# A change to a kernel

A Trainium2 kernel in raw Bass. Each change is traced through the code before it is run; then its result is given, and at the end why.

## The inputs

From the reference program:

~~~python
kernel_name = 'mk_cond_resid_d4_seqx_r4_e2dbf8'
~~~

The reference program's inputs, by name, type and shape:

~~~text
x: float32 [64, 64, 512]
itok_B_1_198: int32 [64]
itok_Bx257_0_4111: int32 [64, 257]
itok_B_37_3939: int32 [64]
itok_B_0_15: int32 [64]
itok_B_0_6: int32 [64]
L0_cond_weights: float32 [200, 64, 64]
L1_cond_Wq: float32 [512, 512]
L1_cond_Wk: float32 [256, 512]
L1_cond_Wv: float32 [256, 512]
L1_cond_Wo: float32 [512, 512]
L1_cond_q_norm_scale: float32 [64]
L1_cond_k_norm_scale: float32 [64]
L1_cond_k_blocks: float32 [4112, 4, 16, 64]
L1_cond_v_blocks: float32 [4112, 4, 16, 64]
L2_cond_W: float32 [16, 512, 512]
L2_cond_b: float32 [16, 512]
L3_cond_W: float32 [512, 512]
L3_cond_A: float32 [8, 16, 512]
L3_cond_Bm: float32 [8, 512, 16]
L3_cond_scalings: float32 [8]
~~~

## The kernel

This version passes the check below. Parts that the changes do not touch are left out, as marked.

~~~python
from contextlib import ExitStack
import concourse.bass as bass
from concourse import mybir
F32 = mybir.dt.float32
I32 = mybir.dt.int32
F32R = mybir.dt.float32r
BF16 = mybir.dt.bfloat16
ALU = mybir.AluOpType
ACT = mybir.ActivationFunctionType
AXX = mybir.AxisListType.X
NB, T, D = 64, 64, 512
PAIRS = NB // 2
P = 128
KC = D // P
H, G, HD = 8, 4, 64
GP = G // 2
BLOCK, NBLK, NPOOL = 16, 257, 4112
# ... lines 18 to 20 left out
SLOTS = 21
SPAN = SLOTS * BLOCK
CH = SPAN // 3
NCH = 3
WSLOTS = 5
NW = NB * WSLOTS
SLOT_MAX = NBLK - SLOTS
RUNS, WRUNS = NBLK - SLOTS + 1, NBLK - WSLOTS + 1
MSPLIT = 512 // (2 * BLOCK)
A_MAX = (NBLK * BLOCK - T) - BLOCK * SLOT_MAX
MASKW = SPAN + A_MAX
# ... lines 32 to 38 left out
SPLACE = NB * SLOTS // 3
SPER = SLOTS // 3
SHIFTW = CH + (SPER - 1) * BLOCK
# ... lines 42 to 45 left out
class Pair:
    def __init__(self, i, par):
        self.i, self.par, self.n = i, par, i * 2 + par
    def move(self, by):
        return Pair(self.i + (self.par + by) // 2, (self.par + by) % 2)
def at(tile, per_tile, i):
    return tile * per_tile + (i + 1)
def wait(eng, sem, value):
    if isinstance(value, int) and value <= 0:
        return
    eng.wait_ge(sem, value)
def wait_all(eng, passed, *pairs):
    for sem, value in pairs:
        wait(eng, sem, value)
    eng.sem_inc(passed, 1)
# ... lines 61 to 65 left out
def build(nc, t, out):
    ctx = ExitStack()
    with ctx:
        def sb(name, shape, dt=F32):
            return ctx.enter_context(nc.sbuf_tensor(name, shape, dt))
        def sem(name):
            return ctx.enter_context(nc.semaphore(name))
        bank = [ctx.enter_context(nc.psum_tensor(f"bank{i}", [P, 512], F32)) for i in range(8)]
        x1_d = nc.dram_tensor("x1_scratch", [PAIRS, P, D], F32).ap()
        qt_d = nc.dram_tensor("qt_scratch", [PAIRS, P, D], F32).ap()
        kv_d = nc.dram_tensor("kv_scratch", [NB * T, KVW], F32).ap()
        tab_d = nc.dram_tensor("tab_scratch", [NB, SLOTS], F32).ap()
        tabw_d = nc.dram_tensor("tabw_scratch", [NB, WSLOTS], F32).ap()
        x_v = t["x"].rearrange("(n p) f -> n p f", p=P)
        kvd_v = kv_d.rearrange("(n p) f -> n p f", p=P)
        out_v = out.rearrange("(n p) f -> n p f", p=P)
        w0_v = t["w0"].rearrange("(s c) d -> s c d", c=T)
        w2_v = t["w2"].rearrange("(e p) f -> e p f", p=P)
        b2_v = t["b2"].unsqueeze(1).to_broadcast([E, T, D])
        ident = sb("ident", [P, P])
        mask = sb("mask", [P, MASKW])
        pm = sb("pm", [P, 1], I32)
        pmf = sb("pmf", [P, 1])
        idxT = sb("idxT", [CH, 2 * NCH, NB], I32)
        moff = sb("moff", [1, NB], I32)
        eid = sb("eid", [1, NB], I32)
        adapt = sb("adapt", [P, NB])
# ... lines 93 to 98 stand in the diff
        def late(tile, which):
            a, n = {"wo": (0, D), "w3": (KC * D, D), "a": (2 * KC * D, P), "b": (2 * KC * D + KC * P, D)}[which]
            k = 1 if which == "b" else KC
            return tile[:, a:a + k * n].rearrange("p (k n) -> p k n", k=k)
        s_const = sem("const_ready")
        s_small = sem("small_in")
        s_tabg = sem("page_numbers_in")
        s_posin = sem("positions_in")
        s_pass_pool = sem("pool_passed")
        s_pass_dve = sem("dve_passed")
        s_prep = sem("prep_step")
        s_wqkv = [sem(f"wqkv_in{k}") for k in range(KC)]
        s_wlate = sem("late_weights_in")
        s_tabout = sem("tables_out")
        s_tabin = sem("tables_back")
        s_cnt = sem("counts_ready")
        s_lw = sem("writers_ready")
        s_placed = sem("writers_placed")
        s_idx = sem("indices_ready")
# ... lines 118 to 123 left out
        s_wlh = sem("late_high")
        s_wl = sem("late_split")
# ... lines 126 to 134 left out
        s_xt = sem("x1t_ready")
        s_qps = sem("q_done")
        s_kvps = sem("kv_done")
        s_qe = sem("q_copied")
        s_kve = sem("kv_copied")
        s_var = sem("variance_ready")
        s_sd = sem("deviation_ready")
        s_rope = sem("rope_step")
        s_qr = sem("rotated_ready")
        s_kr = sem("keys_rotated")
        s_krl = sem("last_keys_rotated")
        s_qtp = sem("q_turned")
        s_qt = sem("qt_ready")
        s_x1o = sem("x1_out")
        s_qto = sem("qt_out")
        s_kvo = sem("kv_out")
# ... lines 151 to 156 stand in the diff
                return pa.enter_context(nc.sbuf_tensor(name, shape, dt))
            wlr = sa("wlr", [P, NWL])
            wqkv = wlr[:, 0:KC * 1024].rearrange("p (k n) -> p k n", k=KC)
            wqh = sa("wqh", [P, KC, 1024], F32R)
            wql = sa("wql", [P, KC, 1024], F32R)
            bd = sa("bd", [P, P])
            X = sa("X", [P, D])
            X1 = sa("X1", [P, D])
            XTH = sa("XTH", [P, KC, P], F32R)
            XTL = sa("XTL", [P, KC, P], F32R)
            QK = sa("QK", [P, H + G, HD])
            SQ = sa("SQ", [P, H + G, HD])
            RT = sa("RT", [P, H + G, HD])
            SW = sa("SW", [P, H + G, HD])
            KVR = sa("KVR", [P, KVW])
            QR = sa("QR", [P, H, HD])
# ... lines 173 to 177 left out
            tab1 = sa("tab1", [P, 2, PAIRS, HD])
            tab2 = sa("tab2", [P, 2, PAIRS, HD])
# ... lines 180 to 182 left out
            kvb = sa("kvb", [P, PAIRS], I32)
            cond = sa("cond", [1, NB], I32)
            pos = sa("pos", [P, PAIRS])
            trig = sa("trig", [P, 5, PAIRS, HD // 2])
            ang, tr, trk = trig[:, 0], trig[:, 1:3], trig[:, 3:5]
            kvi = sa("kvi", [NB, 1], I32)
            kvf = sa("kvf", [NB, 1])
            ti = sa("ti", [NB, 1], I32)
            si = sa("si", [NB, 1], I32)
            slot0 = sa("slot0", [NB, 1])
            slotw = sa("slotw", [NB, 1])
            rw = sa("rw", [NB, 1])
            kri = sa("kri", [1, NB], I32)
            krf = sa("krf", [1, NB])
            kr2 = sa("kr2", [1, NB], I32)
            kr3 = sa("kr3", [1, NB])
            i257 = sa("i257", [NB, NW], I32)
            f257 = sa("f257", [NB, NW])
            i80i = sa("i80i", [NB, WSLOTS * BLOCK], I32)
            u80 = sa("u80", [NB, WSLOTS * BLOCK])
# ... lines 203 to 210 stand in the diff
            mxi = sa("mxi", [NB, WSLOTS], I32)
            mxf = sa("mxf", [NB, WSLOTS])
            row21 = sa("row21", [NB, 1], I32)
# ... lines 214 to 220 stand in the diff
            mr = [shared[:, i * NB * SLOTS:(i + 1) * NB * SLOTS] for i in range(WSLOTS - 1)] + [mr_last[:, :]]
            tab21 = sa("tab21", [NB, SLOTS])
            tab5 = sa("tab5", [NB, WSLOTS])
            flat = trig[0:NB, :, :, :].rearrange("p a b c -> p (a b c)")
            phys = flat[:, 0:SPAN].rearrange("p (m u) -> p m u", u=BLOCK)
            none, some = (trig[0:CH, 3 + i, :, :].rearrange("p b c -> p (b c)")[:, 0:NCH * NB] for i in range(2))
            ew, twb = wlr[0:NB, 0:NW], wlr[0:NB, NW:2 * NW]
            trb = wlr[0:NB, 2 * NW:2 * NW + NB * SLOTS].rearrange("p (b s) -> p b s", s=SLOTS)
            adi = sa("adi", [P, NB], I32)
            adf = sa("adf", [P, NB])
            pni = sa("pni", [P, 1], I32)
            pns = sa("pns", [P, 1], I32)
# ... lines 233 to 239 stand in the diff
                for cut in cuts:
                    if cut + 1 - begin <= 2:
                        for p in range(begin, cut + 1):
                            body(p)
                    else:
                        with eng.Fori(begin, cut + 1) as p:
                            body(p)
                    begin = cut + 1
                    if cut in between:
                        between[cut]()
            def has_pair(q):
                return not isinstance(q, int) or 0 <= q < PAIRS
            def in_turn(*parts):
                def run():
                    for part in parts:
# ... lines 255 to 257 left out
            def is_last(p):
                return isinstance(p, int) and p == PAIRS - 1
            PREP = {}
            @block.vector
            def _(dve):
# ... lines 263 to 297 left out
                rest = angles(EARLY, PAIRS)
# ... lines 299 to 307 left out
                def indices():
# ... lines 309 to 323 left out
                    step(v.scalar_tensor_tensor(rw[:, :], slotw[:, :], -float(BLOCK), kvf[:, :], ALU.mult, ALU.add))
                    yield
                    step(v.scalar_tensor_tensor(krf[:, :], kr3[:, :], float(BLOCK), krf[:, :], ALU.mult, ALU.subtract))
                    yield
                    step(v.tensor_scalar(moff[:, :], krf[:, :], float(A_MAX), None, ALU.add))
                    yield
                    step(v.tensor_copy(f257[:, :], i257[:, :]))
                    step(v.tensor_copy(shift[:, :], shiftf[:, :]))
# ... lines 332 to 344 left out
                    step(v.scalar_tensor_tensor(v80[:, :], u80[:, :], float(T), v80[:, :], ALU.is_lt, ALU.mult))
# ... lines 346 to 348 left out
                    step(v.tensor_copy(v80b[:, :], v80[:, :]))
                    yield
                    by_slot = v80[:, :].rearrange("p (a b) -> p a b", a=WSLOTS)
                    step(v.tensor_scalar(c80[:, :, 0, :], by_slot, pmf[0:NB, 0:1], None, ALU.mult))
                    yield
                    step(v.scalar_tensor_tensor(c80[:, :, 1, :], u80[:, :].rearrange("p (a b) -> p a b", a=WSLOTS),
# ... lines 355 to 361 left out
                    for i in range(WSLOTS):
# ... lines 363 to 367 left out
                    for i in range(WSLOTS):
# ... lines 369 to 373 left out
                    beaten = bank[5][0:NB, 0:WSLOTS * BLOCK].rearrange("p (a b) -> p a b", a=WSLOTS)
                    for part in range(2):
                        step(v.scalar_tensor_tensor(uc[:, :, part, 0:BLOCK], beaten, 0.0, c80[:, :, part, :],
                                                    ALU.is_equal, ALU.mult), "uc")
                    yield
                    io = f257[:, 0:BLOCK].unsqueeze(1).to_broadcast([NB, SLOTS, BLOCK])
                    step(v.scalar_tensor_tensor(phys[:, :, :], tab21[:, :].unsqueeze(2).to_broadcast([NB, SLOTS, BLOCK]),
                                                float(BLOCK), io, ALU.mult, ALU.add))
                    yield
                    for n_ in range(3):
                        dve.wait_ge(s_lw, n_ + 1)
                        step(v.tensor_copy(parts[:, n_ * SPLACE:(n_ + 1) * SPLACE], bank[5 + n_][0:NB, 0:SPLACE]), "parts")
                    yield
                    dve.wait_ge(s_placed, 1)
                    lw, old = (bank[k][0:CH, 0:NCH * NB] for k in (5, 6))
# ... lines 389 to 391 left out
                    step(v.scalar_tensor_tensor(idxT[:, NCH:2 * NCH, :].rearrange("p c b -> p (c b)"), lw, -1.0, none,
                                                ALU.add, ALU.add))
                    v.tensor_tensor(idxT[:, 0:NCH, :].rearrange("p c b -> p (c b)"), old, some, ALU.add
                                    ).then_inc(s_idx, 1)
# ... lines 396 to 404 left out
                def first(q):
                    dve.wait_ge(s_xin, at(q, 16, 15))
                    dve.wait_ge(s_l0, at(q, 1, 0))
                    wait(dve, s_x1o, 16 * q)
# ... lines 409 to 416 left out
                def rotated(p, a, b, q, which):
                    dst, tab = ((RT, tab1), (SW, tab2))[which - 1]
                    v.tensor_tensor(dst[:, a:b, :], QK[:, a:b, :],
                                    tab[:, q, bass.ds(p, 1), :].to_broadcast([P, b - a, HD]),
# ... lines 421 to 423 left out
                def keys_then_queries(p):
                    hh, done = HD // 2, R * p
                    dve.wait_ge(s_kve, p + 1)
                    dve.wait_ge(s_x1o, 16 * PAIRS)
                    dve.wait_ge(s_xtp, PAIRS)
# ... lines 429 to 462 left out
                def body(p):
# ... lines 464 to 471 left out
                    if has_pair(p + 1) and not (isinstance(p, int) and p == 0):
# ... lines 473 to 518 left out
                def late_low(i):
                    def run():
                        dve.wait_ge(s_wlh, i + 1)
                        part = slice(i * 1024, (i + 1) * 1024)
                        split(wlh[:, part], wll[:, part], wlr[:, part]).then_inc(s_wl, 1)
# ... lines 524 to 527 left out
                between.update({7: more_tables(EARLY, 12), 9: more_tables(12, 16), 12: more_tables(16, 20),
                                13: more_tables(20, 24), 14: more_tables(24, 28), 22: more_tables(28, PAIRS)})
# ... lines 530 to 536 left out
            @block.sync
            def _(sp):
                sp.dma_start(cond[:, :], t["cond"].rearrange("(o b) -> o b", o=1)).then_inc(s_cond, 16)
                sp.dma_start(X[:, :], x_v[0]).then_inc(s_xin, 16)
                def blocks(q):
                    numbers = [sp.value_load(cond[0:1, bass.ds(q * 2 + half, 1)], min_val=0, max_val=S0 - 1)
                               for half in range(2)]
                    wait(sp, s_l0, q)
                    for half, number in enumerate(numbers):
                        part = slice(half * T, (half + 1) * T)
                        sp.dma_start(bd[part, part], w0_v[bass.ds(number, 1)]).then_inc(s_bd, 16)
# ... lines 548 to 550 left out
                sp.dma_start(kvb[0:T, :], t["kv2"][0, :].partition_broadcast(T)).then_inc(s_posin, 16)
                sp.dma_start(kvb[T:P, :], t["kv2"][1, :].partition_broadcast(T)).then_inc(s_posin, 16)
# ... lines 553 to 566 left out
                sp.dma_start(x1_d[0], X1[:, :]).then_inc(s_x1o, 16)
                def store_qt(q):
                    sp.wait_ge(s_qt, at(q, 1, 0))
                    sp.dma_start(qt_d[bass.ds(q, 1)], QT[:, :, :, :].rearrange("p b c t -> p (b c t)")
                                 ).then_inc(s_qto, 16)
                def body(p):
                    if has_pair(p + 2):
                        blocks(p + 2)
                    if has_pair(p + 1):
                        sp.wait_ge(s_x1, at(p + 1, 1, 0))
                        sp.dma_start(x1_d[bass.ds(p + 1, 1)], X1[:, :]).then_inc(s_x1o, 16)
                    if has_pair(p + 2):
                        sp.dma_start(X[:, :], x_v[bass.ds(p + 2, 1)]).then_inc(s_xin, 16)
                    if has_pair(p - 2) and not is_last(p - 1):
                        store_qt(p - 2)
                    if has_pair(p - 1):
# ... lines 583 to 588 left out
                        sp.dma_start(kvd_v[bass.ds(p - 1, 1)], rows[:, :]).then_inc(s_kvo, 16)
                    if is_last(p - 1):
                        store_qt(p - 2)
                def tables_out():
                    sp.wait_ge(s_prep, PREP["tables"])
                    sp.dma_start(tab_d, tab21[:, :]).then_inc(s_tabout, 16)
                    sp.dma_start(tabw_d, tab5[:, :]).then_inc(s_tabout, 16)
                def tables_in():
                    sp.wait_ge(s_tabout, 32)
                    sp.dma_start(twb[:, :], tabw_d.rearrange("b s -> (b s)").partition_broadcast(NB)
                                 ).then_inc(s_tabin, 16)
                    sp.dma_start(trb[:, :, :].rearrange("p b s -> p (b s)"),
                                 tab_d.rearrange("b s -> (b s)").partition_broadcast(NB)).then_inc(s_tabin, 16)
                def late_weights(*loads):
                    def run():
                        sp.wait_ge(s_lw, 3)
# ... lines 605 to 612 stand in the diff
                    24: late_weights((late(wlr, "w3"), t["w3T"].rearrange("(k p) n -> p k n", p=P))),
                    25: late_weights((late(wlr, "a"), t["aT"].rearrange("(k p) n -> p k n", p=P)),
                                     (late(wlr, "b")[:, 0, :], t["bT"]))})
                store_qt(PAIRS - 1)
                sp.wait_ge(s_x1o, 16 * PAIRS)
                sp.wait_ge(s_kvo, 16 * PAIRS)
            @block.gpsimd
            def _(pool):
                made = [0]
                def make(ins):
                    made[0] += 1
                    ins.then_inc(s_const, 1)
                    pool.wait_ge(s_const, made[0])
                def counting(tile, step, base, up):
                    make(nc.gpsimd.iota(tile, pattern=[[step, tile.shape[1]]], base=base, channel_multiplier=up))
                counting(pm[0:T, :], 0, 0, 1)
                counting(pm[T:P, :], 0, 0, 1)
# ... lines 630 to 634 left out
                for tile, step, base, up in ((i257[:, :], 1, 0, 0),
                                             (i80i[:, :], 1, 0, 0), (bco[:, :], 0, 1, T), (mxi[:, :], 1, 0, WSLOTS),
                                             (pni[:, :], 0, 0, 1)):
                    counting(tile, step, base, up)
                make(nc.gpsimd.memset(mask[:, :], 0.0))
                make(nc.gpsimd.memset(uc[:, :, :, :], 0.0))
                make(nc.gpsimd.memset(shiftf[:, :], 0.0))
                for h, value in enumerate((float(T), 1.0)):
                    m = shiftf[2 * BLOCK * h:2 * BLOCK * (h + 1), :]
                    make(nc.gpsimd.affine_select(out=m, in_=m, compare_op=ALU.not_equal, fill=value,
                                                 base=(SPER - 1) * BLOCK, pattern=[[-1, SHIFTW]], channel_multiplier=1))
                for j in range(2):
                    m = mask[T * j:T * (j + 1), :]
                    make(nc.gpsimd.affine_select(out=m, in_=m, compare_op=ALU.is_ge, fill=NEG, base=A_MAX,
                                                 pattern=[[-1, MASKW]], channel_multiplier=1))
                    make(nc.gpsimd.affine_select(out=m, in_=m, compare_op=ALU.is_ge, fill=NEG,
                                                 base=WINDOW - 1 - A_MAX, pattern=[[1, MASKW]],
                                                 channel_multiplier=-1))
                assert made[0] == N_CONST
                def body(p):
# ... lines 655 to 664 left out
                    wait(pool, s_kvo, 16 * p)
# ... lines 666 to 671 left out
                def pages():
                    pool.wait_ge(s_prep, PREP["rows"])
                    for out_, table, rows, runs in ((tabi21, "tab21", row21, RUNS), (tabi5, "tab5", row5, WRUNS)):
                        pool.indirect_dma_start(
                            out=out_[:, :], out_offset=None, in_=t[table],
                            in_offset=bass.IndirectOffsetOnAxis(ap=rows[:, 0:1], axis=0),
                            bounds_check=NB * runs - 1, oob_is_err=False).then_inc(s_tabg, 16)
                def first_rows(b, c):
                    def run():
                        if c == 0:
                            pool.wait_ge(s_idx, 1)
# ... lines 683 to 685 left out
                        a = (b * NCH + c) * KVW
                        pool.indirect_dma_start(
                            out=KVE[:, a:a + KVW], out_offset=None, in_=t["pool"],
                            in_offset=bass.IndirectOffsetOnAxis(ap=idxs_e[:, b, c:c + 1], axis=0),
                            bounds_check=NPOOL * BLOCK - 1, oob_is_err=False).then_inc(s_old_e[b][c], 16)
                    return run
                early = {25: first_rows(0, 0), 26: in_turn(first_rows(0, 1), first_rows(0, 2))}
                early.update({27 + c: first_rows(1, c) for c in range(NCH)})
                bodies(pool, body, {9: pages} | early)
                pool.wait_ge(s_kvo, 16 * PAIRS)
                for c in range(NCH):
                    pool.wait_ge(s_old_e[0][c], 16)
                    pool.indirect_dma_start(
                        out=KVE[:, c * KVW:(c + 1) * KVW], out_offset=None, in_=kv_d,
                        in_offset=bass.IndirectOffsetOnAxis(ap=idxs_e[:, 0, NCH + c:NCH + c + 1], axis=0),
                        bounds_check=NB * T - 1, oob_is_err=False).then_inc(s_new_e[0], 16)
            @block.scalar
            def _(act):
# ... lines 704 to 727 left out
                def keys_then_queries(p):
# ... lines 729 to 733 left out
                    act.wait_ge(s_x1, PAIRS)
# ... lines 735 to 740 left out
                    act.wait_ge(s_qto, 16 * (p - 1))
                    act.wait_ge(s_qtp, p)
                    copy(QT[:, :, :, :].rearrange("p b c t -> p c b t"),
                         bank[4][:, :].rearrange("p (c b t) -> p c b t", c=KC, b=2)).then_inc(s_qt, 1)
                    act.wait_ge(s_var, p + 2)
                    nc.scalar.activation(sd[:, 0:H], var[:, 0:H], ACT.Sqrt).then_inc(s_sd, 1)
                def body(p):
# ... lines 748 to 759 left out
                    if has_pair(p - 1):
                        wait(act, s_qto, 16 * (p - 1))
                        act.wait_ge(s_qtp, at(p - 1, 1, 0))
                        copy(QT[:, :, :, :].rearrange("p b c t -> p c b t"),
                             bank[4][:, :].rearrange("p (c b t) -> p c b t", c=KC, b=2)).then_inc(s_qt, 1)
                    if has_pair(p):
                        act.wait_ge(s_var, at(p, 1, 0))
                        nc.scalar.activation(sd[:, :], var[:, :], ACT.Sqrt).then_inc(s_sd, 1)
                        wait(act, s_kvo, 16 * p)
                        copy(KVR[:, G * HD:KVW], bank[3][:, G * HD:KVW]).then_inc(s_ve, 1)
                bodies(act, body, {6: lambda: sines(2, EARLY, PAIRS)} |
                       {26: in_turn(late_high(0), late_high(1))} | {p: late_high(p - 25) for p in (27, 28, 29)})
            @block.tensor
            def _(pe):
                mm = nc.tensor.matmul
                def counts():
                    pe.wait_ge(s_prep, PREP["later"])
                    for i2 in range(WSLOTS):
                        for i in range(WSLOTS):
                            last = mm(bank[5][0:NB, i2 * BLOCK:(i2 + 1) * BLOCK],
                                      later[:, i, :].rearrange("p (b s) -> p b s", s=WSLOTS)[:, :, i2],
                                      v80b[:, i * BLOCK:(i + 1) * BLOCK], start=(i == 0), stop=(i == WSLOTS - 1))
                    last.then_inc(s_cnt, 1)
                def writers():
                    pe.wait_ge(s_prep, PREP["uc"])
                    for n in range(3):
                        for i in range(WSLOTS):
                            last = mm(bank[5 + n][0:NB, 0:SPLACE], uc[:, i, :, :].rearrange("p h u -> p (h u)"),
                                      mr[i][:, n * SPLACE:(n + 1) * SPLACE],
                                      start=(i == 0), stop=(i == WSLOTS - 1))
                        last.then_inc(s_lw, 1)
                def placed():
                    pe.wait_ge(s_prep, PREP["parts"])
                    by = parts[:, :].rearrange("p (b c j) -> p j c b", c=NCH, j=SPER)
                    out_ = bank[5][0:CH, 0:NCH * NB].rearrange("p (c b) -> p c b", c=NCH)
                    for j in range(SPER):
                        at_ = (SPER - 1 - j) * BLOCK
                        mm(out_, shift[:, at_:at_ + CH], by[:, j], start=(j == 0), stop=(j == SPER - 1))
                    flat_ = phys[:, :, :].rearrange("p a b -> p (a b)")
                    for c in range(NCH):
# ... lines 800 to 821 left out
                def body(p):
                    if has_pair(p):
# ... lines 824 to 827 left out
                        for k in range(KC):
                            if isinstance(p, int) and p == 0:
# ... lines 830 to 833 left out
                        if isinstance(p, int) and p in middle:
# ... lines 835 to 841 left out
                    if has_pair(p - 1):
                        pe.wait_ge(s_qr, at(p - 1, 1, 0))
                        wait(pe, s_qt, p - 1)
# ... lines 845 to 848 left out
                        last.then_inc(s_qtp, 1)
                def busy(n):
                    for _ in range(n):
                        mm(bank[6][:, 0:P], ident[:, :], ident[:, :], start=True, stop=True)
                pe.wait_ge(s_const, IDENT_MADE)
                busy(20)
                l0(0)
                busy(4)
                xt(0)
                busy(8)
                bodies(pe, body, {p: lambda: None for p in (18, 19, 20, 21, 22, 23)})
        pb = ExitStack()
        with pb:
            def sbt(name, shape, dt=F32):
                return pb.enter_context(nc.sbuf_tensor(name, shape, dt))
# ... lines 864 to 871 stand in the diff
            PT = [sbt(f"PT{i}", [CH, NCH, P]) for i in range(2)]
            OTH = sbt("OTH", [P, KC, 2, T], F32R)
            OTL = sbt("OTL", [P, KC, 2, T], F32R)
            mx = sbt("mx", [P, 8])
            nb = sbt("nb", [P, 8])
            rs = sbt("rs", [P, 8])
            rinv = sbt("rinv", [P, 8])
            W2 = [[sbt(f"W2{i}{b}", [P, KC * D]) for b in range(2)] for i in range(2)]
            XB1 = sbt("XB1", [P, D])
            XB2 = sbt("XB2", [P, D])
            XB3 = sbt("XB3", [P, D])
            BB = sbt("BB", [P, D])
            XBB = sbt("XBB", [P, D])
            XO = sbt("XO", [P, D])
            XT2 = sbt("XT2", [P, KC, 2, T])
            XTH3 = sbt("XTH3", [P, KC, P], F32R)
            XTL3 = sbt("XTL3", [P, KC, P], F32R)
            XAM = sbt("XAM", [P, 2, T])
# ... lines 890 to 899 stand in the diff
            s_ktp = sem("keys_turned")
            s_kt = sem("kt_ready")
            s_s = sem("scores_done")
            s_mx = sem("max_ready")
            s_m = sem("masked_ready")
            s_e = sem("probs_ready")
            s_ptp = sem("probs_turned")
            s_pt = sem("pt_ready")
            s_pv = sem("pv_done")
            s_rinv = sem("sums_inverted")
            s_pn = sem("probs_normalised")
            s_oth = sem("ot_high")
            s_ot = sem("ot_ready")
            s_o = sem("o_done")
            s_x2 = sem("x2_ready")
            s_x2p = sem("x2_turned")
            s_xt2 = sem("x2t_ready")
            s_bb = sem("bias_rows_in")
            s_xbb = sem("bias_added")
            s_l2 = sem("l2_done")
            s_x3 = sem("x3_ready")
            s_x3p = sem("x3_turned")
            s_xt3h = sem("x3t_high")
            s_xt3 = sem("x3t_ready")
            s_xa = sem("xa_done")
            s_xam = sem("xa_masked")
            s_xah = sem("xa_high")
# ... lines 927 to 933 stand in the diff
                with eng.Fori(2, PAIRS // 2 - 1) as i:
                    body(Pair(i, 0), True, True, True)
                    body(Pair(i, 1), True, True, True)
                for n in range(PAIRS - 2, PAIRS + 2):
                    body(Pair(n // 2, n % 2), n < PAIRS, n <= PAIRS, True)
            def last_dense(p):
                return isinstance(p, int) and p == PAIRS
            def last_pair(pr):
# ... lines 942 to 947 stand in the diff
                    nc.gpsimd.tensor_copy(idxs[k][:, :], idxT[:, :, bass.ds(n, 1)].rearrange("p a o -> p (a o)")
                                          ).then_inc(s_reg[k], 1)
                def body(pr, attention, dense, adapted):
                    if not attention:
                        return
                    p = pr.n
                    def used(b):
                        return 8 * (p - 2) + 4 * (b + 1)
                    def held(b):
                        k = 2 * pr.par + b
                        wait_all(pool, s_pass_pool, (s_pv, used(b)), (s_reg[k], at(pr.i, 1, 0)))
                        for c in range(NCH):
                            pool.indirect_dma_start(
                                out=KV[k][:, c, :], out_offset=None, in_=t["pool"],
                                in_offset=bass.IndirectOffsetOnAxis(ap=idxs[k][:, c:c + 1], axis=0),
                                bounds_check=NPOOL * BLOCK - 1, oob_is_err=False).then_inc(s_old[k][c], 16)
                    def fresh(b):
                        k = 2 * pr.par + b
                        for c in range(NCH):
                            wait_all(pool, s_pass_pool, (s_old[k][c], at(pr.i, 16, 15)))
                            pool.indirect_dma_start(
                                out=KV[k][:, c, :], out_offset=None, in_=kv_d,
                                in_offset=bass.IndirectOffsetOnAxis(ap=idxs[k][:, NCH + c:NCH + c + 1], axis=0),
                                bounds_check=NB * T - 1, oob_is_err=False).then_inc(s_new[k], 16)
                    first = isinstance(p, int) and p == 0
                    if not first:
                        held(0)
                        places(pr, 1)
                        fresh(0)
                        held(1)
                    else:
                        fresh(1)
                    if not last_pair(pr):
                        places(pr.move(1), 0)
                    if not first:
                        fresh(1)
# ... lines 984 to 989 stand in the diff
                                 qt_d[bass.ds(pr.n, 1)]).then_inc(s_qin[pr.par], 16)
                def store(q):
                    sp.wait_ge(s_xo, at(q, 1, 0))
                    sp.dma_start(out_v[bass.ds(q, 1)], XO[:, :]).then_inc(s_ost, 16)
                def windows(pr):
                    for b in range(2):
                        k, n = 2 * pr.par + b, pr.n * 2 + b
# ... lines 997 to 1004 stand in the diff
                        ahead = pr.move(1 + b)
                        if not (isinstance(p, int) and ahead.n >= PAIRS):
                            for c in range(NCH):
                                wait(sp, s_old[2 * ahead.par + 1 - b][c], at(ahead.i, 16, 15))
                    def weights(b):
                        e = sp.value_load(eid[0:1, bass.ds(p * 2 + b, 1)], min_val=0, max_val=E - 1)
                        wait(sp, s_l2, p - 1)
                        landed(b)
                        sp.dma_start(W2[pr.par][b][:, :], w2_v[bass.ds(e, 1)]).then_inc(s_w2in[pr.par][b], 16)
                    def bias_rows():
                        numbers = [sp.value_load(eid[0:1, bass.ds(p * 2 + b, 1)], min_val=0, max_val=E - 1)
                                   for b in range(2)]
                        wait(sp, s_xbb, p)
                        for b, e in enumerate(numbers):
                            sp.dma_start(BB[b * T:(b + 1) * T, :], b2_v[bass.ds(e, 1)]).then_inc(s_bb, 16)
                    if isinstance(p, int) and p == 0:
                        sp.wait_ge(s_new[1], 16 * NCH)
                    if isinstance(p, int) and p == 0:
                        sp.wait_ge(s_qto, 16 * PAIRS)
# ... lines 1024 to 1029 stand in the diff
                        store(p - 2)
                    if not attention:
                        return
                    wait(sp, s_x2, p)
                    sp.dma_start(XB1[:, :], x1_d[bass.ds(p, 1)]).then_inc(s_x1in, 16)
                    bias_rows()
                    weights(1)
                bodies(sp, body)
# ... lines 1038 to 1043 stand in the diff
                    act.wait_ge(s_ktp, at(pr.n, 4, 2 * b + gp))
                    copy(KT[b][:, gp, :], bank[4][:, 0:SPAN]).then_inc(s_kt, 1)
                def exp(p, u):
                    act.wait_ge(s_m, at(p, 8, u))
                    wait(act, s_ptp, p * 8 + u - 1)
                    nc.scalar.activation(PR[u % 2][:, :], SM[u % 2][:, :], ACT.Exp, bias=nb[:, u:u + 1],
                                         scale=SCALE, accum_out=rs[:, u:u + 1]).then_inc(s_e, 1)
                def probs(p, u):
                    act.wait_ge(s_ptp, at(p, 8, u))
                    wait(act, s_pv, p * 8 + u - 1)
                    copy(PT[u % 2][:, :, :].rearrange("p c t -> p (c t)"),
                         bank[2 + u % 2][0:CH, 0:NCH * P]).then_inc(s_pt, 1)
                def heads(p, b):
                    act.wait_ge(s_pv, at(p, 8, 4 * b + 3))
                    wait(act, s_o, p)
                    copy(OTH[:, :, b, :], bank[5][:, 0:256].rearrange("p (c t) -> p c t", c=KC)).then_inc(s_oth, 1)
# ... lines 1060 to 1080 left out
                        act.wait_ge(s_x2p, at(q, 1, 0))
                        copy(XT2[:, :, :, :].rearrange("p k b t -> p (k b t)"), bank[7][:, :]).then_inc(s_xt2, 1)
                    if attention:
                        probs(p, 2)
                        probs(p, 3)
                        keys(pr, 1, 1)
                        exp(p, 4)
                        exp(p, 5)
                        heads(p, 0)
                        probs(p, 4)
                        probs(p, 5)
                        if not last_pair(pr):
                            keys(pr.move(1), 0, 0)
                        exp(p, 6)
                        exp(p, 7)
                keys(Pair(0, 0), 0, 0)
# ... lines 1097 to 1102 stand in the diff
                def masked(pr, u):
                    p, k = pr.n, 2 * pr.par + u // 4
                    wait_all(dve, s_pass_dve, (s_fm[k], at(pr.i, 16, 15)), (s_e, p * 8 + u - 1), (s_s, at(p, 8, u)))
                    v.tensor_tensor_reduce(out=SM[u % 2][:, :], in0=bank[u % 2][:, 0:SPAN], in1=FM[k][:, :],
                                           scale=1.0, scalar=-3e38, op0=ALU.add, op1=ALU.max,
                                           accum_out=mx[:, u:u + 1]).then_inc(s_mx, 1)
                    dve.wait_ge(s_mx, at(p, 8, u))
                    v.tensor_scalar(nb[:, u:u + 1], mx[:, u:u + 1], -SCALE, None, ALU.mult).then_inc(s_m, 1)
                def norm(p, j):
                    dve.wait_ge(s_e, at(p, 8, 2 * j + 1))
                    v.reciprocal(rinv[:, 2 * j:2 * j + 2], rs[:, 2 * j:2 * j + 2]).then_inc(s_rinv, 1)
                    dve.wait_ge(s_rinv, at(p, 4, j))
                    for g2 in range(2):
                        v.tensor_scalar(PR[g2][:, :], PR[g2][:, :], rinv[:, 2 * j + g2:2 * j + g2 + 1], None,
                                        ALU.mult).then_inc(s_pn, 1)
                def heads(p, b):
# ... lines 1119 to 1129 left out
                def body(pr, attention, dense, adapted):
# ... lines 1131 to 1142 left out
                    if adapted:
                        dve.wait_ge(s_xa, at(r, 1, 0))
                        v.tensor_tensor(XAM[:, :, :], bank[1 if last_dense(p) else 7][:, 0:P].rearrange("p (b t) -> p b t", b=2),
                                        adapt[:, bass.ds(r * 2, 2)].unsqueeze(2).to_broadcast([P, 2, T]),
# ... lines 1147 to 1168 left out
                    if dense:
                        dve.wait_ge(s_x2, at(q, 1, 0))
                        dve.wait_ge(s_bb, at(q, 32, 31))
                        wait(dve, s_x3, q)
                        v.tensor_tensor(XBB[:, :], XB2[:, :], BB[:, :], ALU.add).then_inc(s_xbb, 1)
                    if last_dense(p):
                        out_sum(r, 0)
                        dve.wait_ge(s_xo, r + 1)
                    if attention:
                        masked(pr, 6)
                        masked(pr, 7)
                    if dense:
                        dve.wait_ge(s_xbb, at(q, 1, 0))
                        x3(q)
                    if attention:
                        norm(p, 3)
# ... lines 1185 to 1190 stand in the diff
                def turn_x(tile, s_done):
                    for k in range(KC):
                        last = nc.tensor.transpose(bank[7][:, k * P:(k + 1) * P], tile[:, k * P:(k + 1) * P],
                                                   ident[:, :])
                    last.then_inc(s_done, 1)
                def keys(pr, b, gp):
                    k = 2 * pr.par + b
                    wait(pe, s_kt, 4 * pr.n + 2 * b + gp)
                    if gp == 0:
                        pe.wait_ge(s_new[k], at(pr.i, 16 * NCH, 16 * NCH - 1))
                    for c in range(NCH):
                        last = nc.tensor.transpose(bank[4][:, c * CH:(c + 1) * CH],
                                                   KV[k][:, c, gp * P:(gp + 1) * P], ident[0:CH, 0:CH])
                    last.then_inc(s_ktp, 1)
                def scores(pr, j):
                    p, b, gp = pr.n, j // 2, j % 2
                    if j == 0:
                        pe.wait_ge(s_qin[pr.par], at(pr.i, 16, 15))
                    pe.wait_ge(s_kt, at(p, 4, j))
                    wait(pe, s_mx, p * 8 + 2 * j)
                    for g2 in range(2):
                        rows = slice(g2 * HD, (g2 + 1) * HD)
                        mm(bank[g2][:, 0:SPAN],
                           QB[pr.par][rows, b, 2 * gp:2 * gp + 2, :].rearrange("p c t -> p (c t)"),
                           KT[b][rows, gp, :], start=True, stop=True).then_inc(s_s, 1)
                def turn(p, u):
                    pe.wait_ge(s_pn, at(p, 8, u))
                    wait(pe, s_pt, p * 8 + u - 1)
                    for c in range(NCH):
# ... lines 1220 to 1222 left out
                def values(pr, j):
# ... lines 1224 to 1227 left out
                    for c in range(NCH):
                        for g2 in range(2):
                            g = 2 * gp + g2
                            last = mm(bank[5][g2 * HD:(g2 + 1) * HD, gp * P:(gp + 1) * P],
                                      KV[2 * pr.par + b][:, c, (G + g) * HD:(G + g + 1) * HD], PT[g2][:, c, :],
                                      start=(c == 0), stop=(c == NCH - 1))
                            if c == NCH - 1:
# ... lines 1235 to 1243 left out
                def expert(pr, a, b):
# ... lines 1245 to 1247 left out
                    for k in range(a, b):
                        for half in range(2):
                            if k == 0:
                                pe.wait_ge(s_w2in[pr.par][half], at(pr.i, 16, 15))
                            last = mm(bank[6][half * T:(half + 1) * T, :], XT2[:, k, half, :],
                                      W2[pr.par][half][:, k * D:(k + 1) * D], start=(k == 0), stop=(k == KC - 1),
# ... lines 1254 to 1354 left out
                keys(Pair(0, 0), 0, 0)
                bodies(pe, body)
def kernel(**inputs):
# ... lines 1358 to 1364 left out
    wq = a["L1_cond_Wq"].reshape(H, HD, D)[order].reshape(H * HD, D)
    wo = a["L1_cond_Wo"].reshape(D, H, HD)[:, order].reshape(D, H * HD)
    def rows(pool):
        return pool.transpose(0, 2, 1, 3).reshape(NPOOL * BLOCK, G * HD)
    half = HD // 2
    arrays = {
        "x": a["x"].reshape(NB * T, D),
        "w0": a["L0_cond_weights"].reshape(S0 * T, T),
        "cond": cond,
        "kv2": kv.reshape(PAIRS, 2).T,
        "kv": kv,
        "tab21": np.lib.stride_tricks.sliding_window_view(tab, SLOTS, axis=1).reshape(NB * RUNS, SLOTS),
        "tab5": np.lib.stride_tricks.sliding_window_view(tab, WSLOTS, axis=1).reshape(NB * WRUNS, WSLOTS),
# ... lines 1378 to 1383 left out
        "wqkv": np.concatenate([wq, a["L1_cond_Wk"], a["L1_cond_Wv"]]).T,
        "woT": wo.T,
        "pool": np.concatenate([rows(a["L1_cond_k_blocks"]), rows(a["L1_cond_v_blocks"])], axis=1),
        "w2": a["L2_cond_W"].reshape(E, KC, P, D).transpose(0, 2, 1, 3).reshape(E * P, KC * D),
        "b2": a["L2_cond_b"],
        "w3T": a["L3_cond_W"].T,
        "aT": a["L3_cond_A"].reshape(NA * RANK, D).T,
        "bT": a["L3_cond_Bm"].transpose(0, 2, 1).reshape(NA * RANK, D),
# ... lines 1392 to 1396 left out
    out = nc.dram_tensor("out_dram", (NB * T, D), F32, kind="ExternalOutput").ap()
    build(nc, t, out)
    r = run_bass_kernel_spmd(nc, [{f"in_{k}": v for k, v in arrays.items()}], core_ids=[0])
    return r.results[0]["out_dram"].reshape(NB, T, D)
~~~

## The check

Each version is built for the chip and then run in the instruction-level simulator with its race detector on. The run must end, and the outputs must be finite and agree with the reference within bounds. A version can fail by a data race, a semaphore race, a deadlock, NaN or inf, wrong values, a read of memory that it has not written, or a refusal by the build. The simulator fills memory that was never written with NaN and refuses most reads of bytes that still belong to an earlier tile. The race detector takes semaphore waits and drains, with what follows from them, as order. Queue order serves between TensorE's matmuls and transposes, except in the row-tile case below; on another engine it does not order a compute instruction's write after an earlier compute instruction's read, whatever the distance. It also counts as data races, when nothing orders them, two engines on one PSUM bank and 32-partition quadrant, reads included; two matmuls from different row tiles of one tiling mode into one bank and quadrant; and two Pool instructions in which different Q7 cores both read or both write the same 16 partitions, the cores being counted from each operand's start partition. A wait on an engine's compute instruction covers its earlier compute instructions. Most reads of SBUF or PSUM bytes last written under another tensor's name are refused, padding included.

## Change 1, to the kernel above

~~~diff
--- before.py
+++ after.py
@@ -93,6 +93,9 @@
         KVE = sb("KVE", [CH, 2 * NCH * KVW])
         idxs_e = sb("idxs_e", [CH, 2, 2 * NCH], I32)
         QT = sb("QT", [P, 2, KC, T])
+        early = sb("early", [P, D + 2 * SPAN])
+        QB0 = early[:, 0:D].rearrange("p (b c t) -> p b c t", b=2, c=KC)
+        FM_e = [early[:, D + i * SPAN:D + (i + 1) * SPAN] for i in range(2)]
         NWL = KC * D * 2 + KC * P + D
         wlh = sb("wlh", [P, NWL], F32R)
         wll = sb("wll", [P, NWL], F32R)
@@ -151,6 +154,8 @@
         s_reg_e = [sem(f"gather_args{i}") for i in range(2)]
         s_old_e = [[sem(f"kv_old{i}_{c}") for c in range(NCH)] for i in range(2)]
         s_new_e = [sem(f"kv_new{i}") for i in range(2)]
+        s_fm_e = [sem(f"window_mask_in{i}") for i in range(2)]
+        s_qin_e = sem("qt_in0")
         pa = ExitStack()
         with pa:
             def sa(name, shape, dt=F32):
@@ -203,8 +208,9 @@
             v80 = sa("v80", [NB, WSLOTS * BLOCK])
             c80 = sa("c80", [NB, WSLOTS, 2, BLOCK])
             uc = sa("uc", [NB, WSLOTS, 2, 2 * BLOCK], BF16)
-            parts = sa("parts", [NB, NB * SLOTS], BF16)
-            shiftf = sa("shiftf", [NB, SHIFTW])
+            parts = early[0:NB, 0:NB * SLOTS // 2].bitcast(BF16)
+            f_at = NB * SLOTS // 2 + WSLOTS * BLOCK // 2
+            shiftf = early[0:NB, f_at:f_at + SHIFTW]
             shift = sa("shift", [NB, SHIFTW], BF16)
             bco = sa("bco", [NB, 1], I32)
             bcf = sa("bcf", [NB, 1])
@@ -214,7 +220,7 @@
             row5 = sa("row5", [NB, 1], I32)
             tabi21 = sa("tabi21", [NB, SLOTS], I32)
             tabi5 = sa("tabi5", [NB, WSLOTS], I32)
-            v80b = sa("v80b", [NB, WSLOTS * BLOCK], BF16)
+            v80b = early[0:NB, NB * SLOTS // 2:NB * SLOTS // 2 + WSLOTS * BLOCK // 2].bitcast(BF16)
             later = sa("later", [NB, WSLOTS, NW], BF16)
             shared = KVE[0:NB, 0:(WSLOTS - 1) * NB * SLOTS // 2].bitcast(BF16)
             mr_last = sa("mr_last", [NB, NB * SLOTS], BF16)
@@ -233,7 +239,7 @@
             pnf = sa("pnf", [P, 1])
             scal = sa("scal", [P, 1])
             N_SMALL = 6
-            block = pa.enter_context(nc.Block())
+            block = ctx.enter_context(nc.Block())
             def bodies(eng, body, between={}):
                 cuts = sorted({1, PAIRS - 3, PAIRS - 2, PAIRS - 1, PAIRS} | set(between))
                 begin = 0
@@ -605,8 +611,16 @@
                         for dst, src in loads:
                             sp.dma_start(dst, src).then_inc(s_wlate, 16)
                     return run
+                def first_pair():
+                    sp.wait_ge(s_idx, 1)
+                    sp.wait_ge(s_qto, 16)
+                    sp.dma_start(QB0.rearrange("p b c t -> p (b c t)"), qt_d[0]).then_inc(s_qin_e, 16)
+                    for b in range(2):
+                        m0 = sp.value_load(moff[0:1, b:b + 1], min_val=0, max_val=A_MAX)
+                        sp.dma_start(FM_e[b], mask[:, bass.ds(m0, SPAN)]).then_inc(s_fm_e[b], 16)
                 sp.wait_ge(s_const, N_CONST)
                 bodies(sp, body, {
+                    28: first_pair,
                     12: tables_out,
                     13: tables_in,
                     23: late_weights((late(wlr, "wo"), t["woT"].rearrange("(k p) n -> p k n", p=P))),
@@ -864,8 +878,8 @@
             KV = [KVE[:, i * NCH * KVW:(i + 1) * NCH * KVW].rearrange("p (c f) -> p c f", c=NCH) for i in range(2)]
             KV += [sbt(f"KV{i}", [CH, NCH, KVW]) for i in range(2, 4)]
             idxs = [idxs_e[:, i, :] for i in range(2)] + [sbt(f"idxs{i}", [CH, 2 * NCH], I32) for i in range(2, 4)]
-            FM = [sbt(f"FM{i}", [P, SPAN]) for i in range(4)]
-            QB = [sbt(f"QB{i}", [P, 2, KC, T]) for i in range(2)]
+            FM = FM_e + [sbt(f"FM{i}", [P, SPAN]) for i in range(2, 4)]
+            QB = [QB0, sbt("QB1", [P, 2, KC, T])]
             KT = [sbt(f"KT{i}", [P, GP, SPAN]) for i in range(2)]
             SM = [sbt(f"SM{i}", [P, SPAN]) for i in range(2)]
             PR = [sbt(f"PR{i}", [P, SPAN]) for i in range(2)]
@@ -890,10 +904,10 @@
             XAH = sbt("XAH", [P, P], F32R)
             XAL = sbt("XAL", [P, P], F32R)
             s_reg = s_reg_e + [sem(f"gather_args{i}") for i in range(2, 4)]
-            s_fm = [sem(f"window_mask_in{i}") for i in range(4)]
+            s_fm = s_fm_e + [sem(f"window_mask_in{i}") for i in range(2, 4)]
             s_old = s_old_e + [[sem(f"kv_old{i}_{c}") for c in range(NCH)] for i in range(2, 4)]
             s_new = s_new_e + [sem(f"kv_new{i}") for i in range(2, 4)]
-            s_qin = [sem(f"qt_in{i}") for i in range(2)]
+            s_qin = [s_qin_e, sem("qt_in1")]
             s_x1in = sem("x1_in")
             s_w2in = [[sem(f"w2_in{i}{b}") for b in range(2)] for i in range(2)]
             s_ost = sem("out_stored")
@@ -927,7 +941,11 @@
             s_xal = sem("xa_split")
             s_l3 = sem("l3_done")
             s_xo = sem("out_ready")
-            block = pb.enter_context(nc.Block())
+            def first_stage_done(eng):
+                eng.wait_ge(s_qt, PAIRS)
+                eng.wait_ge(s_wl, 5)
+                eng.wait_ge(s_x1o, 16 * PAIRS)
+                eng.wait_ge(s_kvo, 16 * PAIRS)
             def bodies(eng, body):
                 for n in range(4):
                     body(Pair(n // 2, n % 2), True, n >= 1, n >= 2)
@@ -942,6 +960,7 @@
                 return isinstance(pr.n, int) and pr.n == PAIRS - 1
             @block.gpsimd
             def _(pool):
+                first_stage_done(pool)
                 def places(pr, b):
                     k, n = 2 * pr.par + b, pr.n * 2 + b
                     wait_all(pool, s_pass_pool, (s_new[k], 16 * NCH * pr.i))
@@ -984,6 +1003,7 @@
                 bodies(pool, body)
             @block.sync
             def _(sp):
+                first_stage_done(sp)
                 def queries(pr):
                     wait(sp, s_s, 8 * (pr.n - 1))
                     sp.dma_start(QB[pr.par][:, :, :, :].rearrange("p b c t -> p (b c t)"),
@@ -997,8 +1017,6 @@
                         m0 = sp.value_load(moff[0:1, bass.ds(n, 1)], min_val=0, max_val=A_MAX)
                         wait(sp, s_mx, 8 * (pr.n - 2) + 4 * (b + 1))
                         sp.dma_start(FM[k][:, :], mask[:, bass.ds(m0, SPAN)]).then_inc(s_fm[k], 16)
-                queries(Pair(0, 0))
-                windows(Pair(0, 0))
                 def body(pr, attention, dense, adapted):
                     p = pr.n
                     def landed(b):
@@ -1024,6 +1042,8 @@
                     if attention and not last_pair(pr):
                         queries(pr.move(1))
                         windows(pr.move(1))
+                    if isinstance(p, int) and p == 0:
+                        sp.wait_ge(s_new[3], 16 * NCH)
                     if attention:
                         weights(0)
                     if adapted:
@@ -1038,6 +1058,7 @@
                 sp.wait_ge(s_ost, 16 * PAIRS)
             @block.scalar
             def _(act):
+                first_stage_done(act)
                 def copy(dst, src):
                     return nc.scalar.activation(dst, src, ACT.Copy)
                 def keys(pr, b, gp):
@@ -1097,6 +1118,7 @@
                 bodies(act, body)
             @block.vector
             def _(dve):
+                first_stage_done(dve)
                 v = nc.vector
                 def low(dst, exact, high):
                     return v.tensor_tensor(dst, exact, high.bitcast(F32), ALU.subtract)
@@ -1185,6 +1207,7 @@
                 bodies(dve, body)
             @block.tensor
             def _(pe):
+                first_stage_done(pe)
                 mm = nc.tensor.matmul
                 wo_h, wo_l, w3_h, w3_l = late(wlh, "wo"), late(wll, "wo"), late(wlh, "w3"), late(wll, "w3")
                 a_h, a_l, b_h, b_l = late(wlh, "a"), late(wll, "a"), late(wlh, "b"), late(wll, "b")
~~~

### Trace

**1. The diff, hunk by hunk.**
- `early` [P, D + 2*SPAN] joins `ctx`; `QB0` and `FM_e` are views of it.
- `s_fm_e` and `s_qin_e` are created early.
- `parts`, `shiftf` and `v80b` become views of `early`.
- The first `nc.Block()` now enters `ctx`.
- `first_pair` is added on SP after body 28: one query load and two window-mask loads for pair 0.
- `FM`, `QB`, `s_fm` and `s_qin` take the early entries; tensors FM0, FM1 and QB0 leave `pb`.
- The second Block goes; `first_stage_done` (s_qt, s_wl, s_x1o, s_kvo) stands at the head of each engine's second part.
- SP loses `queries(Pair(0, 0))` and `windows(Pair(0, 0))` and gains a wait on `s_new[3]` at p = 0.

**2. Ranges in `early`.** SPAN = 336, so there are 512 + 672 = 1184 fp32 columns. `QB0` is 0..512, `FM_e[0]` 512..848, `FM_e[1]` 848..1184. `parts` takes 64*21/2 = 672 columns, 0..672, which is 1344 bf16. `v80b` takes 40 columns, 672..712, which is 80 bf16. SHIFTW = 112 + 6*16 = 208, so `shiftf` is 712..920. The three old users are disjoint, and 920 < 1184. All are views of one tensor, so every read finds bytes written under `early`. `shiftf` gets its memset before the affine selects, and `parts` is filled by three copies of 448 columns. The three loads write all 128 partitions of all their columns. `QB0` is 2*4*64 = 512 elements, the size of one `qt_d` row. The Pool function's local dictionary `early` shadows the name only inside that function, where the tensor is not indexed.

**3. Do the early loads overwrite scratch still in use?** `first_pair` waits `s_idx` >= 1. That increment is on the DVE write of `idxT[:, 0:NCH]`, which follows `dve.wait_ge(s_placed, 1)`. `placed` on PE reads `parts` and `shift`; `counts`, which reads `v80b`, feeds the `beaten` step and so precedes `uc`, `writers` and `parts`. `shiftf` is read by the DVE copy into `shift`, earlier on DVE. A wait on a DVE instruction covers its earlier ones, so all three readers precede the DMAs. `moff` is a DVE step inside the same generator, hence also ordered before `value_load`. `mask` is complete by `sp.wait_ge(s_const, N_CONST)`. m0 <= 272 and 272 + 336 = 608 = MASKW, in bounds. Closed by the `s_idx` wait.

**4. Is `s_qto` >= 16 proof that row 0 of `qt_d` landed?** The Trainium skill's DMA page warns that two DMAs in flight on one semaphore can fill each other's count. Here ACT waits `s_qto` 16*(p-1) before refilling the single `QT`, and `store_qt(q)` waits `s_qt` q+1. Store 1 is issued only after store 0 reached its full 16, and so on up to store 26, which SP issues in body 28. Only store 0's increments can meet 16. It closes.

**5. Can SP hang at `first_pair`?** The cuts now include 28: after 25 comes Fori(26, 29), then `first_pair`, then body(29) as a plain call. Every body still runs once. Pool stops after its body 25 for `s_idx` in `first_rows(0, 0)`, whereas SP's path to the end of body 28 includes storing `rows` for pair 27. The exact rotation wait is in left-out lines, but Pool paces on `s_kvo` 16*p, and `s_idx` must come without Pool's later bodies for the starting kernel to run. The named waits also put `late_weights` at 23 behind `s_lw` 3, near the end of the index work. Does the index work need SP's pairs 29 and later? Pool's halt at 25 would already have starved those pairs, so it does not. No cycle.

**6. Does `first_stage_done` replace the block boundary for `pa` memory and PSUM?**
- ACT: the last pair's copy into `QT` raises `s_qt` to 32. `keys_then_queries(31)` gives 31, then its `sd` square root, and body 32 gives 32. Nothing printed follows on ACT.
- PE: that copy waits `s_qtp` 32, raised by the last transpose, so all PE reads and writes are covered, the `busy` writes to bank 6 included.
- DVE: that transpose waits `s_qr` 32, covering the rotation and everything earlier. The late splits, which read `wlr`, are five in number and are covered by `s_wl` 5.
- SP: stores from `X1` are covered by `s_x1o` 512 and stores of key/value rows by `s_kvo` 512. Loads into `X`, `bd`, `wlr` and the tables have consumers on the chains above.
- Pool: its key arithmetic feeds the stored rows, hence `s_kvo`, and its query arithmetic raises `s_qr`, which stands behind `s_qt` 32; its page-number loads are waited for by DVE. Its tail DMAs touch `KVE` and `idxs_e`, which live in `ctx`.
- `s_qto` is missing from the list. Is `QT` reused? It is in `ctx` and no second-part line writes it. `queries(pr.move(1))` follows SP's `s_qto` 16*PAIRS wait.

So bank 4's first new transpose follows ACT's last read of bank 4, and `W2`, `KT` and the others follow the last users of the old bytes.

**7. Same-engine data without the old boundary.** `adapt`, written by DVE, is read by DVE in XAM. The Trainium skill's Vector page says the DRAIN after every DVE op does not make a same-engine read-after-write safe. DVE itself waits `s_qt` 32, which passes through its own `s_qr` 32, so the earlier write is complete. `wlh` from ACT is consumed by DVE's low split before `s_wl` 5, and PE waits that, so `wlh` and `wll` are both ordered. `idxT` read by Pool is after Pool's own `s_idx` wait. `eid` is loaded with `s_wlate`, whose wait is in left-out lines.

**8. Counts for pair 0.** `s_qin[0]` gets one 16 and PE waits at(0,16,15) = 16. `s_fm[0]` and `s_fm[1]` get 16 each and DVE waits 16. Pair 1 uses QB1 and FM2/FM3, whose counts start at 0 and whose waits on `s_s` and `s_mx` are <= 0. Pair 2 reloads QB0 after `s_s` 8 and FM0 after `s_mx` 4, which brings the semaphores to 32. Middle pair 10 (i = 5) wants 96, six loads. Pair 30 wants 16*16 = 256, sixteen loads counting the early one. No load is doubled or missing.

**9. The added wait `s_new[3]` >= 48.** At Pool p = 0: `fresh(1)`, then `places(pair 1, 0)` with threshold 0. At p = 1: `held(0)` has used = -4, `places(pr, 1)`, `fresh(0)`, `held(1)` has used = 0, `places(pair 2, 0)` wants `s_new[0]` 48, already given by the first part, then `fresh(1)`, which raises `s_new[3]` to 48. None of these needs SP's weights or rows. Could later increments meet the 48? Pair 3's gathers wait for `s_pv` 16, which needs PE to have used pair 1's values after its own 48. It closes.

**10. Space.** `pb` trades 4736 bytes for 4736. Stage one grows by 4736 - 2688 - 832 - 160 = 1056 bytes per partition. Printed `ctx` tensors come to about 65,336 bytes and printed `pa` tensors to about 145,000, near 210,400 of the about 212,800 usable. Tensors in left-out lines also count, so the total cannot be formed. This stays an open risk.

**11. One Block, each engine given twice.** The printed lines do not show whether the builder chains two bodies of one engine; no fault can be read from them. If chained, each engine runs its first part and then its waits.

**12. Weighing.** No certain fault was found. The riskiest new access is the DMA into `FM_e[0]` over `parts`, `v80b` and `shiftf`; it is closed by `sp.wait_ge(s_idx, 1)`, whose increment follows `s_placed`. Reuse of `pa` bytes is closed by `s_qt` 32, `s_wl` 5 and `s_kvo` 512. What remains is the unformed space total and left-out tail instructions. The forecast is a pass.

Verdict before the run: it passes the check (chance of passing: 82 in 100).

### Result

The version passed the check.

## Why change 1 passed

A near version failed with a data race:

~~~text
RaceCondition: Single-core race (core 0)
READ(wlr) without proper synchronization with prior op WRITE(idxs2) which is Pool instruction #165, but this READ is only synchronized with Pool instructions through #158.
Prior Instruction I-2627 :  PL TensorCopy out=[dt.int32@idxs2_set:[[6, 112], [1, 6]]] in=[dt.int32@idxT_set+2:[[384, 112], [64, 6]]]  update:S[gather_args2]++1
Current Instruction I-975 : DVE TensorTensor wait:S[late_high]>=4 out=[dt.float32r@wll_set+3072:[[5120, 128], [1, 1024]]] in=[dt.float32@wlr_set+3072:[[5120, 128], [1, 1024]], dt.float32@wlh_set+3072:[[5120, 128], [1, 1024]]] op=AluOpType.subtract  update:S[late_split]++1
~~~

From that version to this one:

~~~diff
--- before.py
+++ after.py
@@ -942,4 +942,9 @@
             s_l3 = sem("l3_done")
             s_xo = sem("out_ready")
+            def first_stage_done(eng):
+                eng.wait_ge(s_qt, PAIRS)
+                eng.wait_ge(s_wl, 5)
+                eng.wait_ge(s_x1o, 16 * PAIRS)
+                eng.wait_ge(s_kvo, 16 * PAIRS)
             def bodies(eng, body):
                 for n in range(4):
@@ -956,4 +961,5 @@
             @block.gpsimd
             def _(pool):
+                first_stage_done(pool)
                 def places(pr, b):
                     k, n = 2 * pr.par + b, pr.n * 2 + b
@@ -998,4 +1004,5 @@
             @block.sync
             def _(sp):
+                first_stage_done(sp)
                 def queries(pr):
                     wait(sp, s_s, 8 * (pr.n - 1))
@@ -1052,4 +1059,5 @@
             @block.scalar
             def _(act):
+                first_stage_done(act)
                 def copy(dst, src):
                     return nc.scalar.activation(dst, src, ACT.Copy)
@@ -1111,4 +1119,5 @@
             @block.vector
             def _(dve):
+                first_stage_done(dve)
                 v = nc.vector
                 def low(dst, exact, high):
@@ -1199,4 +1208,5 @@
             @block.tensor
             def _(pe):
+                first_stage_done(pe)
                 mm = nc.tensor.matmul
                 wo_h, wo_l, w3_h, w3_l = late(wlh, "wo"), late(wll, "wo"), late(wlh, "w3"), late(wll, "w3")
~~~

The change moves the first Block into `ctx` with `block = ctx.enter_context(nc.Block())` and drops the second. No block end then separates the last users of the `pa` tensors from the first writers of the `pb` tensors that take their bytes. The near version has no `first_stage_done`, and its message shows the cost.

Pool's TensorCopy I-2627, which matches `places(pr.move(1), 0)` for pair 1, writes `idxs2`. Its only wait there is for `16 * NCH * pr.i` = 0, which `wait` skips. DVE's I-975, the late split at offset 3072, reads `wlr` at bytes that overlap. It was synchronized only through Pool #158, while the write is #165.

In this version Pool first runs `eng.wait_ge(s_wl, 5)`. NWL is 5120, five parts of 1024, and each `late_low` increments `s_wl`, so all five reads of `wlr` precede the write. The waits on `s_qt`, `s_x1o` and `s_kvo` cover the other chains.

The early loads into `early` are held by `sp.wait_ge(s_idx, 1)`. DVE raises it after `dve.wait_ge(s_placed, 1)`, so after the use of `parts`. The rule, from the check and the message, is that reused bytes need semaphore order between engines. In the kernel before the change the two separate Blocks stood there; likely their boundary gave that order.

On a chip. No chip run of this version is shown, and a pass in the simulator leaves that open.

The trace in hindsight. Step 6 decided it: "five in number and are covered by `s_wl` 5" names the very wait that the near version lacks, and the same `wlr` reads. Step 3 closed the other real risk, the DMAs over `parts`, `v80b` and `shiftf`. The sums of step 10 recount: 4736 - 3680 = 1056 bytes of growth, and 65,336 bytes of printed `ctx` tensors. The result settles its open total, since the build found space, and step 11's doubt about giving each engine two bodies in one Block. Step 5 leaned on left-out rotation waits, and step 6 on left-out consumers of SP's loads and left-out tail instructions; the pass in the simulator agrees with both.

To carry over. When a block boundary between two stages that share memory is removed, list each engine's last access to the released tensors and check that every engine writing the reused bytes waits on a semaphore raised after it, Pool's first small copy included.
